# A change to a kernel

A Trainium2 kernel in raw Bass for eight cores. Each change is traced through the code before it is run; then its result is given, and at the end why.

## The inputs

From the reference program:

~~~python
kernel_name = 'mk_seq_preln_d1_jaxref_1024_4457af'
def setup_inputs(seed: int = 0):
    np.random.seed(seed)
    _w = jnp.asarray
    def _L0_attn_setup():
        import jax, jax.numpy as jnp
        import numpy as np
        from jax import lax
        DIM = 1024
        B, N = (4, 4096)
        def _rmsnorm(x, gamma):
            scale = jnp.asarray(x.shape[-1], x.dtype) ** 0.5
            norm = jnp.sqrt(jnp.sum(x * x, axis=-1, keepdims=True))
            return x / jnp.maximum(norm, 1e-12) * scale * gamma
        key = jax.random.key(seed)
        k1, k2 = jax.random.split(key)
        x = jax.random.normal(k1, (B, N, DIM), dtype=jnp.float32)
        w_qkva = jax.random.normal(k2, (3 * DIM, DIM), dtype=jnp.float32) * DIM ** (-0.5)
        gamma = jnp.ones((DIM,), dtype=jnp.float32)
        return {'x': x, 'w_qkva': w_qkva, 'gamma': gamma}
    _L0_attn_in = _L0_attn_setup()
    def _L0_ffn_setup():
        import jax, jax.numpy as jnp
        import numpy as np
        B, S, D, E, H = (4, 4096, 1024, 8, 128)
        key = jax.random.key(seed)
        ks = jax.random.split(key, 7)
        s_in = 1.0 / np.sqrt(D)
        s_h = 1.0 / np.sqrt(H)
        return {'x': jax.random.normal(ks[0], (B, S, D), dtype=jnp.float32), 'W1': jax.random.normal(ks[1], (E, D, H), dtype=jnp.float32) * s_in, 'b1': jax.random.normal(ks[2], (E, H), dtype=jnp.float32) * s_in, 'W2': jax.random.normal(ks[3], (E, H, D), dtype=jnp.float32) * s_h, 'b2': jax.random.normal(ks[4], (E, D), dtype=jnp.float32) * s_h, 'Wg': jax.random.normal(ks[5], (D, E), dtype=jnp.float32) * s_in, 'bg': jax.random.normal(ks[6], (E,), dtype=jnp.float32) * s_in}
    _L0_ffn_in = _L0_ffn_setup()
    _d = {
        "L0_attn_x": _L0_attn_in["x"],
        "L0_attn_w_qkva": _L0_attn_in["w_qkva"],
        "L0_attn_gamma": _L0_attn_in["gamma"],
        "L0_ffn_W1": _L0_ffn_in["W1"],
        "L0_ffn_b1": _L0_ffn_in["b1"],
        "L0_ffn_W2": _L0_ffn_in["W2"],
        "L0_ffn_b2": _L0_ffn_in["b2"],
        "L0_ffn_Wg": _L0_ffn_in["Wg"],
        "L0_ffn_bg": _L0_ffn_in["bg"],
    }
    _x0 = _d["L0_attn_x"]
    _d["L0_attn_x"] = jax.random.normal(jax.random.fold_in(jax.random.key(seed), 1), (8, 2048, 1024), dtype=_x0.dtype)
    del _x0
    return _d
~~~

## The kernel

This version passes the check below.

~~~python
import contextlib
import numpy as np
import concourse.bass as bass
import concourse.mybir as mybir
from concourse.bass_utils import run_bass_kernel_spmd
F32 = mybir.dt.float32
BF16 = mybir.dt.bfloat16
I32 = mybir.dt.int32
ALU = mybir.AluOpType
AF = mybir.ActivationFunctionType
AX = mybir.AxisListType
D = 1024
KC = 8
E = 8
H = 128
T = 2048
TC = 512
NCH = T // TC
NT = TC // 128
class Lane:
    def __init__(self, sem):
        self.sem = sem
        self.n = 0
        self.q = []
        self.met = {}
    def _waits(self, after):
        out = []
        for tok in after:
            if tok is None:
                continue
            sem, val = tok
            if self.met.get(sem, 0) < val:
                self.met[sem] = val
                out.append((sem, val))
        return out
    def do(self, fn, *after, tick=True):
        waits = self._waits(after)
        if tick:
            self.n += 1
        sem = self.sem
        def run(eng):
            for s, v in waits:
                eng.wait_ge(s, v)
            ins = fn(eng)
            if tick:
                ins.then_inc(sem, 1)
        self.q.append(run)
        return (sem, self.n)
    def dma(self, fn, chan, *after):
        waits = self._waits(after)
        chan.n += 16
        sem = chan.sem
        def run(eng):
            for s, v in waits:
                eng.wait_ge(s, v)
            fn(eng).then_inc(sem, 16)
        self.q.append(run)
        return (sem, chan.n)
    def wait(self, *after):
        waits = self._waits(after)
        def run(eng):
            for s, v in waits:
                eng.wait_ge(s, v)
        self.q.append(run)
class Chan:
    def __init__(self, sem):
        self.sem = sem
        self.n = 0
def build_program():
    nc = bass.Bass("TRN2", target_bir_lowering=False)
    din = lambda n, s: nc.dram_tensor(n, s, F32, kind="ExternalInput").ap()
    xd = din("xd", [NCH, 128, KC * TC])
    xt = din("xt", [NCH, 128, NT * D])
    wqd = din("wqd", [KC, 128, 3 * KC * 128])
    w1d = din("w1d", [128, E * KC * 128])
    w2d = din("w2d", [128, KC * E * 128])
    wgd = din("wgd", [128, KC * 128])
    b2d = din("b2d", [E, D])
    gamd = din("gamd", [128, KC])
    b1d = din("b1d", [32, E * H])
    nmd = din("nmd", [128, 1])
    bgd = din("bgd", [128, E])
    idd = din("idd", [128, 128])
    outd = nc.dram_tensor("outd", [NCH, 128, KC * TC], F32, kind="ExternalOutput").ap()
    gscr = nc.dram_tensor("gscr", [NCH, E, TC], BF16, kind="Internal").ap()
    stack = contextlib.ExitStack()
    with stack:
        sb = lambda n, s, dt: stack.enter_context(nc.sbuf_tensor(n, s, dt))
        wq = sb("wq", [128, KC, 3, KC, 128], BF16)
        w1 = sb("w1", [128, E, KC, 128], BF16)
        w2 = sb("w2", [128, KC, E, 128], BF16)
        wgx = sb("wgx", [128, KC, 128], BF16)
        w1b = sb("w1b", [128, E, 128], BF16)
        b2p = sb("b2p", [128, D], BF16)
        sele = sb("sele", [128, 128], BF16)
        selw = sb("selw", [128, 128], BF16)
        ones = sb("ones", [128, 128], BF16)
        ident = sb("ident", [128, 128], F32)
        identb = sb("identb", [128, 128], BF16)
        gam = sb("gam", [128, KC], F32)
        nm = sb("nm", [128, 1], F32)
        bgr = sb("bgr", [128, E], F32)
        wgs = sb("wgs", [128, E], F32)
        xb = [sb(f"xb{i}", [128, KC, TC], F32) for i in range(2)]
        xtok = sb("xtok", [128, NT, D], F32)
        xn = sb("xn", [128, NT, D], BF16)
        pb = [sb(f"pb{i}", [128, KC, TC], BF16) for i in range(3)]
        h1g = sb("h1g", [128, E, TC], BF16)
        grep = sb("grep", [128, E, TC], BF16)
        NSQ = 3
        sqr = [sb(f"sqr{i}", [128, TC], BF16) for i in range(NSQ)]
        asig = [sb(f"asig{i}", [128, TC], F32) for i in range(2)]
        NSC = 4
        sc = [sb(f"sc{i}", [128, TC], F32) for i in range(NSC)]
        rowsb = sb("rowsb", [128, TC], F32)
        gro = [sb(f"gro{i}", [128, TC], BF16) for i in range(2)]
        carry = sb("carry", [128, KC], F32)
        tm = sb("tm", [128, NT, 128], F32)
        tmi = sb("tmi", [128, NT, 10], F32)
        s8 = sb("s8", [128, NT, E], F32)
        u8 = sb("u8", [128, NT, E], F32)
        hi2 = sb("hi2", [128, NT, 2], BF16)
        vv = sb("vv", [128, NT], F32)
        aa = sb("aa", [128, NT], F32)
        bb = sb("bb", [128, NT], F32)
        rr = sb("rr", [128, NT], F32)
        r2 = sb("r2", [128, NT], F32)
        va = sb("va", [128, NT], F32)
        r1 = sb("r1", [128, NT], F32)
        nb1 = sb("nb1", [128, NT], F32)
        warm = sb("warm", [128, 2], F32)
        bst = sb("bst", [128, NT, 2, 6], F32)
        mv = sb("mv", [128, NT, 2], F32)
        h_of = [pb[0], pb[1], pb[1], pb[1]]
        xbf_of = [pb[2], pb[0], pb[2], pb[0]]
        ps = [stack.enter_context(nc.psum_tensor(f"ps{i}", [128, TC], F32)) for i in range(8)]
        NRING = 5
        psT = ps[7]
        psR = [ps[5], ps[6]]
        sem = lambda n: stack.enter_context(nc.semaphore(n))
        PE, ACT, DVE, POOL, SP = [Lane(sem(f"s_{n}")) for n in ("pe", "act", "dve", "pool", "sp")]
        chan = lambda n: Chan(sem(n))
        ms = {}
        ms["warm"] = DVE.do(lambda e: e.memset(warm[:], 1.0))
        ms["ones"] = POOL.do(lambda e: e.memset(ones[:], 1.0 / D))
        ms["se0"] = POOL.do(lambda e: e.memset(sele[:], 0.0))
        ms["sele"] = POOL.do(lambda e: e.memset(sele[:, 9:10], 1.0 / D), ms["se0"])
        ms["sw0"] = POOL.do(lambda e: e.memset(selw[:], 0.0))
        ms["selw"] = POOL.do(lambda e: e.memset(selw[:, 16:19], -1.0), ms["sw0"])
        ms["b2"] = POOL.do(lambda e: e.memset(b2p[:], 0.0))
        ms["tm"] = POOL.do(lambda e: e.memset(tm[:], 0.0))
        b1f = h1g[:].rearrange("p a b -> p (a b)").bitcast(F32)[:, 0:E * H]
        b1h = h1g[:, 4:6, :].rearrange("p a b -> p (a b)")
        ms["b1"] = POOL.do(lambda e: e.memset(b1f, 0.0))
        id_t = SP.dma(lambda e: e.dma_start(out=ident[:], in_=idd), chan("d_id"))
        xt_ch = [chan(f"d_xt{i}") for i in range(NT)]
        xt_t = {0: []}
        for i in range(NT):
            xt_t[0].append(SP.dma(lambda e, i=i: e.dma_start(
                out=xtok[:, i, :], in_=xt[0, :, i * D:(i + 1) * D]), xt_ch[i]))
        gam_t = SP.dma(lambda e: e.dma_start(out=gam[:], in_=gamd), chan("d_gam"))
        POOL.wait(xt_t[0][1])
        wq_t = [None] * KC
        def load_wq(j):
            if j == 0:
                wq_t[j] = [POOL.dma(lambda e, i=i: e.dma_start(
                    out=wq[:, 0, i], in_=wqd[0, :, i * 1024:(i + 1) * 1024]), chan(f"d_wq0{i}")) for i in range(3)]
            else:
                wq_t[j] = [POOL.dma(lambda e: e.dma_start(out=wq[:, j], in_=wqd[j]), chan(f"d_wq{j}"))] * 3
        load_wq(0)
        load_wq(1)
        wg_t = POOL.dma(lambda e: e.dma_start(out=wgx[:], in_=wgd), chan("d_wg"))
        for j in range(2, KC):
            load_wq(j)
        w1_t, w2_t = [], []
        for h in range(2):
            w1_t.append(POOL.dma(lambda e, h=h: e.dma_start(
                out=w1[:, 4 * h:4 * h + 4], in_=w1d[:, h * 4096:(h + 1) * 4096]), chan(f"d_w1{h}")))
        b2_t = POOL.dma(lambda e: e.dma_start(out=b2p[0:E, :], in_=b2d), chan("d_b2"), ms["b2"])
        for h in range(2):
            w2_t.append(POOL.dma(lambda e, h=h: e.dma_start(
                out=w2[:, 4 * h:4 * h + 4], in_=w2d[:, h * 4096:(h + 1) * 4096]), chan(f"d_w2{h}")))
        ring = {"i": 0}
        ring_free = [None] * NRING
        sc_i = {"i": 0}
        sc_free = [None] * NSC
        as_free = [None] * 2
        sq_i = {"i": 0}
        sq_free = [None] * NSQ
        psR_free = [None, None]
        gro_free = [[], []]
        xn_free = [None] * NT
        st = {"psT": None, "rowsb": None, "tm": ms["tm"], "grep": None, "h1g": None, "carry": [None] * KC}
        C = [dict(x2=[None] * KC, xbf=[None] * KC, h=[None] * KC, bn=[None] * NT, xn=[None] * NT,
                  h1g=[None] * E) for _ in range(NCH)]
        x_t = {c: [None] * KC for c in range(NCH)}
        def load_xd(c, q, *after):
            t = SP.dma(lambda e: e.dma_start(out=xb[c % 2][:, 2 * q:2 * q + 2, :],
                                             in_=xd[c, :, q * 1024:(q + 1) * 1024]), chan(f"d_xd{c}{q}"), *after)
            x_t[c][2 * q] = t
            x_t[c][2 * q + 1] = t
        def load_xt(c, i, *after):
            xt_t.setdefault(c, [None] * NT)[i] = SP.dma(lambda e: e.dma_start(
                out=xtok[:, i, :], in_=xt[c, :, i * D:(i + 1) * D]), xt_ch[i], C[c - 1]["xn"][i], *after)
        def ring_take():
            b = ring["i"] % NRING
            ring["i"] += 1
            return b
        def sc_take():
            b = sc_i["i"] % NSC
            sc_i["i"] += 1
            return b
        def newton(v, v_tok, out_ap, *out_after):
            t = DVE.do(lambda e: e.tensor_scalar(rr[:].bitcast(I32), v[:].bitcast(I32), 1, None,
                                                 ALU.arith_shift_right), v_tok)
            t = DVE.do(lambda e: e.tensor_scalar(rr[:].bitcast(I32), rr[:].bitcast(I32), -1.0, 1597463007.0,
                                                 ALU.mult, ALU.add), t)
            for it in range(3):
                t = DVE.do(lambda e: e.tensor_tensor(aa[:], rr[:], rr[:], ALU.mult), t)
                t = DVE.do(lambda e: e.scalar_tensor_tensor(bb[:], aa[:], -0.5, v[:], ALU.mult, ALU.mult), t)
                if it < 2:
                    t = DVE.do(lambda e: e.scalar_tensor_tensor(rr[:], bb[:], 1.5, rr[:], ALU.add, ALU.mult), t)
                else:
                    t = DVE.do(lambda e: e.scalar_tensor_tensor(out_ap, bb[:], 1.5, rr[:], ALU.add, ALU.mult),
                               t, *out_after)
                if it == 0:
                    yield t
            yield t
        def ln1_bn(c, i):
            for h in range(2):
                t = DVE.do(lambda e, h=h: e.bn_stats(bst[:, i, h, :], xtok[:, i, h * TC:(h + 1) * TC]), xt_t[c][i])
            C[c]["bn"][i] = DVE.do(lambda e: e.bn_aggr(mv[:, i, :], bst[:, i, :, :].rearrange("p a b -> p (a b)")), t)
        def ln1_small(c):
            t = DVE.do(lambda e: e.tensor_scalar_max(va[:], mv[:, :, 1], 9.765625e-33), C[c]["bn"][NT - 1])
            for t in newton(va, t, r1[:], C[c - 1]["xn"][NT - 1]):
                yield
            C[c]["r1"] = DVE.do(lambda e: e.scalar_tensor_tensor(nb1[:], mv[:, :, 0], -1.0, r1[:],
                                                                 ALU.mult, ALU.mult), t)
            yield
        def ln1_norm(c, i):
            C[c]["xn"][i] = ACT.do(lambda e: e.activation(xn[:, i, :], xtok[:, i, :], AF.Identity,
                                                          bias=nb1[:, i:i + 1], scale=r1[:, i:i + 1]),
                                   C[c]["r1"], xn_free[i])
        def ln1_turn(c, kp):
            b = ring_take()
            pbf = ps[b][:].bitcast(BF16)
            dst = h_of[c]
            for k in (2 * kp, 2 * kp + 1):
                for i in range(NT):
                    off = (k % 2) * TC + i * 128
                    t = PE.do(lambda e, k=k, i=i, off=off: e.matmul(
                        pbf[:, off:off + 128], xn[:, i, k * 128:(k + 1) * 128], identb[:],
                        start=True, stop=True, is_transpose=True),
                        C[c]["xn"][i], ms["identb"], ring_free[b] if (k % 2 == 0 and i == 0) else None,
                        tick=(k % 2 == 1 and i == NT - 1))
            for k in (2 * kp, 2 * kp + 1):
                ev = ACT.do(lambda e, k=k: e.activation(dst[:, k, :], pbf[:, (k % 2) * TC:(k % 2 + 1) * TC], AF.Copy,
                                                        scale=gam[:, k:k + 1]), t, gam_t,
                            C[c - 1].get("pe_q") if c >= 2 else None)
                C[c]["h"][k] = ev
            ring_free[b] = ev
            if kp == 3:
                for i in range(NT):
                    xn_free[i] = t
        def ln2_small(psT_tok):
            bc = lambda ap: ap.unsqueeze(2).broadcast_to([128, NT, E])
            t0 = DVE.do(lambda e: e.tensor_copy(tmi[:], psT[:].rearrange("p (t m) -> p t m", m=128)[:, :, 0:10]),
                        psT_tok)
            st["psT"] = t0
            t = DVE.do(lambda e: e.tensor_tensor(aa[:], tmi[:, :, 8], tmi[:, :, 8], ALU.mult), t0)
            t = DVE.do(lambda e: e.tensor_tensor(vv[:], tmi[:, :, 9], aa[:], ALU.subtract), t)
            t = DVE.do(lambda e: e.tensor_scalar(vv[:], vv[:], 0.0, 1e-5, ALU.max, ALU.add), t)
            u = DVE.do(lambda e: e.tensor_tensor(u8[:], wgs[:].unsqueeze(1).broadcast_to([128, NT, E]),
                                                 tmi[:, :, 8:9].broadcast_to([128, NT, E]), ALU.mult), wgs_tok)
            u = DVE.do(lambda e: e.tensor_tensor(s8[:], tmi[:, :, 0:8], u8[:], ALU.subtract), u)
            yield
            for r in newton(vv, t, r2[:]):
                yield
            t = DVE.do(lambda e: e.tensor_tensor(s8[:], s8[:], bc(r2[:]), ALU.mult), r, u)
            t = DVE.do(lambda e: e.tensor_tensor(s8[:], s8[:], bgr[:].unsqueeze(1).broadcast_to([128, NT, E]),
                                                 ALU.add), t, bg_t)
            t2 = DVE.do(lambda e: e.tensor_reduce(aa[:], s8[:], AX.X, ALU.max), t)
            t = DVE.do(lambda e: e.tensor_tensor(s8[:], s8[:], bc(aa[:]), ALU.subtract), t2)
            ex = ACT.do(lambda e: e.activation(u8[:], s8[:], AF.Exp), t)
            yield
            s = DVE.do(lambda e: e.tensor_tensor(vv[:], vv[:], r2[:], ALU.mult), r)
            h = DVE.do(lambda e: e.tensor_copy(hi2[:, :, 0], tmi[:, :, 8]))
            h2 = DVE.do(lambda e: e.tensor_copy(hi2[:, :, 1], vv[:]), s)
            for col, src in ((16, 0), (18, 0), (19, 1), (21, 1)):
                DVE.do(lambda e, col=col, src=src: e.tensor_copy(tm[:, :, col], hi2[:, :, src]), h2, st["tm"])
            DVE.do(lambda e: e.tensor_tensor(tm[:, :, 17], tmi[:, :, 8], hi2[:, :, 0], ALU.subtract), h2)
            DVE.do(lambda e: e.tensor_tensor(tm[:, :, 20], vv[:], hi2[:, :, 1], ALU.subtract), h2)
            yield
            s = DVE.do(lambda e: e.tensor_reduce(aa[:], u8[:], AX.X, ALU.add), ex)
            s = DVE.do(lambda e: e.reciprocal(bb[:], aa[:]), s)
            s = DVE.do(lambda e: e.tensor_tensor(tm[:, :, 0:8], u8[:], bc(bb[:]), ALU.mult), s, st["tm"])
            st["sm"] = DVE.do(lambda e: e.tensor_tensor(tm[:, :, 8:16], tm[:, :, 0:8], bc(r2[:]), ALU.mult), s)
            yield
        def cs_step(c, k):
            b = sq_i["i"] % NSQ
            sq_i["i"] += 1
            prior = {0: None, 1: C[0].get("pe_q"), 2: C[0].get("pe_h1"), 3: C[1].get("pe_h1")}[c]
            src = xb[c % 2][:, k, :]
            t1 = ACT.do(lambda e: e.activation(xbf_of[c][:, k, :], src, AF.Copy), C[c]["x2"][k], prior)
            t2 = ACT.do(lambda e: e.activation(sqr[b][:], src, AF.Square), C[c]["x2"][k], sq_free[b])
            C[c]["xbf"][k] = t1
            C[c].setdefault("cs", {})[k] = (b, t1, t2)
        def rows_step(c, k):
            bank = c % 2
            b, t1, t2 = C[c]["cs"][k]
            PE.do(lambda e: e.matmul(psR[bank][:], wgx[:, k, :], xbf_of[c][:, k, :], start=(k == 0), stop=False),
                  t1, psR_free[bank] if k == 0 else None, wg_t, tick=False)
            t = PE.do(lambda e: e.matmul(psR[bank][:], sele[:], sqr[b][:], start=False, stop=(k == KC - 1)),
                      t2, ms["sele"])
            sq_free[b] = t
            C[c]["rows"] = t
        def rows_out(c):
            t = ACT.do(lambda e: e.activation(rowsb[:], psR[c % 2][:], AF.Copy), C[c]["rows"], st["rowsb"])
            psR_free[c % 2] = t
            C[c]["rowsb"] = t
        def fwd_transposes(c):
            for i in range(NT):
                t = PE.do(lambda e, i=i: e.matmul(psT[:, i * 128:(i + 1) * 128], rowsb[:, i * 128:(i + 1) * 128],
                                                  ident[:], start=True, stop=True, is_transpose=True),
                          C[c]["rowsb"], st["psT"], id_t, tick=(i == NT - 1))
            st["rowsb"] = t
            C[c]["fwd"] = t
        bounce_ch = {n: chan(f"d_b{n}") for n in ("go", "gi")}
        def back(c):
            for i in range(NT):
                t = PE.do(lambda e, i=i: e.matmul(psT[:, i * 128:(i + 1) * 128], tm[:, i, :],
                                                  ident[:], start=True, stop=True, is_transpose=True),
                          st["psT"], st["sm"], id_t, tick=(i == NT - 1))
            st["tm"] = t
            gb = gro[c % 2]
            ta = ACT.do(lambda e: e.activation(gb[:], psT[:], AF.Copy), t, *gro_free[c % 2])
            st["psT"] = ta
            C[c]["gro"] = ta
            go = SP.dma(lambda e: e.dma_start(out=gscr[c], in_=gb[E:2 * E, :]), bounce_ch["go"], ta)
            C[c]["gi"] = SP.dma(lambda e: e.dma_start(out=grep[:], in_=gscr[c].partition_broadcast(128)),
                                bounce_ch["gi"], go, st["grep"])
            gro_free[c % 2] = [go]
        wt = ACT.do(lambda e: e.activation(warm[:, 1:2], warm[:, 0:1], AF.Sqrt), ms["warm"])
        ms["identb"] = ACT.do(lambda e: e.activation(identb[:], ident[:], AF.Copy), id_t)
        turn_bank = [psT, psR[0], psR[1], ps[4]]
        def head_stats(i):
            ln1_bn(0, i)
            t = DVE.do(lambda e: e.tensor_scalar_max(va[:, i:i + 1], mv[:, i, 1:2], 9.765625e-33), C[0]["bn"][i])
            C[0].setdefault("sd", {})[i] = ACT.do(lambda e: e.activation(vv[:, i:i + 1], va[:, i:i + 1], AF.Sqrt), t, wt)
        def head_norm(i):
            t = DVE.do(lambda e: e.reciprocal(r1[:, i:i + 1], vv[:, i:i + 1]), C[0]["sd"][i])
            C[0]["r1"] = DVE.do(lambda e: e.scalar_tensor_tensor(nb1[:, i:i + 1], mv[:, i, 0:1], -1.0, r1[:, i:i + 1],
                                                                 ALU.mult, ALU.mult), t)
            ln1_norm(0, i)
        def head_turn(i):
            pbf = turn_bank[i][:].bitcast(BF16)
            for k in range(KC):
                t = PE.do(lambda e, k=k: e.matmul(pbf[:, k * 128:(k + 1) * 128], xn[:, i, k * 128:(k + 1) * 128],
                                                  identb[:], start=True, stop=True, is_transpose=True),
                          C[0]["xn"][i], ms["identb"], tick=(k == KC - 1))
            xn_free[i] = t
            ev = DVE.do(lambda e: e.tensor_tensor(
                h_of[0][:, :, i * 128:(i + 1) * 128], pbf.rearrange("p (k t) -> p k t", t=128),
                gam[:].unsqueeze(2).broadcast_to([128, KC, 128]), ALU.mult), t, gam_t)
            return ev
        head_stats(0)
        head_stats(1)
        head_norm(0)
        head_stats(2)
        head_norm(1)
        e0 = head_turn(0)
        head_stats(3)
        head_norm(2)
        e1 = head_turn(1)
        head_norm(3)
        e2 = head_turn(2)
        e3 = head_turn(3)
        st["psT"], psR_free[0], psR_free[1], ring_free[4] = e0, e1, e2, e3
        C[0]["h"] = [e3] * KC
        load_xd(0, 0)
        load_xt(1, 0, wq_t[0][2])
        load_xt(1, 1, wq_t[1][0])
        load_xd(0, 1)
        load_xt(1, 2, wq_t[2][0])
        load_xd(0, 2)
        load_xt(1, 3, wq_t[3][0])
        load_xd(0, 3)
        bg_t = SP.dma(lambda e: e.dma_start(out=bgr[:], in_=bgd), chan("d_bg"))
        nm_t = SP.dma(lambda e: e.dma_start(out=nm[:], in_=nmd), chan("d_nm"))
        b1_t = SP.dma(lambda e: e.dma_start(out=b1f[0:32, :], in_=b1d), chan("d_b1"), ms["b1"])
        wgs_tok = None
        def gate_sums():
            for k in range(KC):
                t = PE.do(lambda e, k=k: e.matmul(psT[:, 0:E], ones[:], wgx[:, k, 0:E], start=(k == 0),
                                                  stop=(k == KC - 1)), wg_t, ms["ones"], st["psT"], tick=(k == KC - 1))
            t = DVE.do(lambda e: e.tensor_scalar_mul(wgs[:], psT[:, 0:E], float(D)), t)
            st["psT"] = t
            return t
        w1b_tok = [None, None]
        def w1_sums(h):
            b = ring_take()
            for k in range(KC):
                t = PE.do(lambda e, k=k: e.matmul(ps[b][:], selw[:], w1[:, 4 * h:4 * h + 4, k, :], start=(k == 0),
                                                  stop=(k == KC - 1)),
                          w1_t[h], ms["selw"], ring_free[b] if k == 0 else None, tick=(k == KC - 1))
            sl = slice(h * 512, (h + 1) * 512)
            t = DVE.do(lambda e: e.tensor_tensor(b1f[:, sl], ps[b][:], b1f[:, sl], ALU.add), t, b1_t)
            ring_free[b] = t
            t = DVE.do(lambda e: e.tensor_copy(b1h[:, sl], b1f[:, sl]), t)
            w1b_tok[h] = DVE.do(lambda e: e.scalar_tensor_tensor(
                w1b[:, 4 * h:4 * h + 4, :].rearrange("p a b -> p (a b)"), b1h[:, sl], nm[:, 0:1], b1f[:, sl],
                ALU.mult, ALU.add), t, nm_t)
            st["h1g"] = w1b_tok[h]
        def phase_a(c, hooks):
            h = C[c]["h"]
            hbc = h_of[c]
            xc = xb[c % 2]
            def hook(key):
                for fn in hooks.get(key, []):
                    fn()
            def group(j):
                banks = [ring_take() for _ in range(3)]
                ba, bk, bq = banks
                mm = [None] * 3
                def proj(i):
                    for k in range(KC):
                        mm[i] = PE.do(lambda e, k=k: e.matmul(
                            ps[banks[i]][:], wq[:, j, i, k, :], hbc[:, k, :], start=(k == 0),
                            stop=(k == KC - 1)), h[k] if j == 0 else None, wq_t[j][i],
                            ring_free[banks[i]] if k == 0 else None, tick=(k == KC - 1))
                proj(0)
                asl = j % 2
                sg = ACT.do(lambda e: e.activation(asig[asl][:], ps[ba][:], AF.Sigmoid), mm[0], as_free[asl])
                ring_free[ba] = sg
                hook((j, 0))
                proj(1)
                s = sc_take()
                init = 0.0 if c == 0 else carry[:, j:j + 1]
                sn = DVE.do(lambda e: e.tensor_tensor_scan(sc[s][:], asig[asl][:], ps[bk][:], init,
                                                           ALU.mult, ALU.add),
                            sg, mm[1], sc_free[s], st["carry"][j])
                as_free[asl] = sn
                ring_free[bk] = sn
                cy = DVE.do(lambda e: e.tensor_copy(carry[:, j:j + 1], sc[s][:, TC - 1:TC]), sn)
                st["carry"][j] = cy
                hook((j, 1))
                proj(2)
                at = DVE.do(lambda e: e.tensor_tensor(sc[s][:], ps[bq][:], sc[s][:], ALU.mult), mm[2], cy)
                ring_free[bq] = at
                x2 = POOL.do(lambda e: e.tensor_tensor(xc[:, j, :], xc[:, j, :], sc[s][:], ALU.add),
                             at, x_t[c][j])
                sc_free[s] = x2
                C[c]["x2"][j] = x2
                if j == KC - 1:
                    C[c]["pe_q"] = mm[2]
                hook((j, 2))
            for j in range(KC):
                group(j)
        def phase_f(c, hooks):
            def hook(key):
                for fn in hooks.get(key, []):
                    fn()
            xc = xb[c % 2]
            gb = gro[c % 2]
            def expert(e_):
                b = ring_take()
                for k in range(KC):
                    PE.do(lambda e, k=k: e.matmul(ps[b][:], w1[:, e_, k, :], xbf_of[c][:, k, :],
                                                  start=(k == 0), stop=False),
                          C[c]["xbf"][k] if e_ == 0 else None, w1_t[e_ // 4],
                          ring_free[b] if k == 0 else None, tick=False)
                t = PE.do(lambda e: e.matmul(ps[b][:], w1b[:, e_, :], gb[:], start=False, stop=True),
                          C[c]["gro"], w1b_tok[e_ // 4])
                mt = DVE.do(lambda e: e.scalar_tensor_tensor(h1g[:, e_, :], ps[b][:], 0.0, grep[:, e_, :],
                                                             ALU.max, ALU.mult), t, C[c]["gi"], st["h1g"])
                ring_free[b] = mt
                C[c]["h1g"][e_] = mt
                C[c]["pe_h1"] = t
                if e_ == E - 1:
                    st["grep"] = mt
                hook(("h", e_))
            sts = [chan(f"d_st{c}{q}") for q in range(4)]
            step = 2 if c < NCH - 1 else 1
            C[c]["st"] = {}
            def outtile(d):
                b = ring_take()
                PE.do(lambda e: e.matmul(ps[b][:], b2p[:, d * 128:(d + 1) * 128], gb[:], start=True, stop=False),
                      C[c]["gro"], b2_t, ring_free[b], tick=False)
                for e_ in range(E):
                    t = PE.do(lambda e, e_=e_: e.matmul(ps[b][:], w2[:, d, e_, :], h1g[:, e_, :],
                                                        start=False, stop=(e_ == E - 1)),
                              C[c]["h1g"][e_], w2_t[d // 4], tick=(e_ == E - 1))
                o = DVE.do(lambda e: e.tensor_tensor(xc[:, d, :], ps[b][:], xc[:, d, :], ALU.add), t,
                           C[c]["cs"][d][1], C[c]["cs"][d][2])
                ring_free[b] = o
                if d % step == step - 1:
                    lo = d - step + 1
                    C[c]["st"][d // 2] = SP.dma(lambda e: e.dma_start(
                        out=outd[c, :, lo * TC:(d + 1) * TC], in_=xc[:, lo:d + 1, :]), sts[d // 2], o)
                if d == KC - 1:
                    st["h1g"] = t
                    gro_free[c % 2].append(t)
                if d % 2 == 1 and d > 2 and c + 2 < NCH:
                    load_xd(c + 2, d // 2 - 1, C[c]["st"][d // 2 - 1])
                hook(("y", d))
            for e_ in range(E):
                expert(e_)
            for d in range(KC):
                outtile(d)
            if c + 2 < NCH:
                load_xd(c + 2, 3, C[c]["st"][3])
        def add(hooks, key, fn):
            hooks.setdefault(key, []).append(fn)
        def slices(hooks, gen_fn, keys):
            box = {}
            def first():
                box["g"] = gen_fn()
                next(box["g"])
            add(hooks, keys[0], first)
            for key in keys[1:]:
                add(hooks, key, lambda: next(box["g"], None))
            add(hooks, keys[-1], lambda: [None for _ in box["g"]])
        def stat_hooks(hooks, c):
            for k in range(KC - 1):
                add(hooks, (k + 1, 2), lambda k=k: cs_step(c, k))
                add(hooks, (k + 1, 2), lambda k=k: rows_step(c, k))
        def ln2_hooks(hooks, c, p):
            add(hooks, p[0], lambda: cs_step(c, KC - 1))
            add(hooks, p[1], lambda: rows_step(c, KC - 1))
            add(hooks, p[1], lambda: rows_out(c))
            add(hooks, p[2], lambda: fwd_transposes(c))
            slices(hooks, lambda: ln2_small(C[c]["fwd"]), p[3:9])
            add(hooks, p[9], lambda: back(c))
        A_PLACES = [(0, 2), (1, 0), (1, 1), (1, 1), (1, 2), (2, 1), (2, 2), (3, 2), (4, 1), (5, 0)]
        F_PLACES = [("h", 0), ("h", 1), ("h", 2), ("h", 2), ("h", 3), ("h", 4), ("h", 5), ("h", 7), ("y", 0), ("y", 1)]
        hk = {}
        stat_hooks(hk, 0)
        add(hk, (1, 2), lambda: gate.update(t=gate_sums()))
        gate = {}
        for n, i in ((2, 0), (3, 1), (4, 2), (5, 3)):
            add(hk, (n, 2), lambda i=i: ln1_bn(1, i))
        slices(hk, lambda: ln1_small(1), [(5, 2), (5, 2), (6, 1)])
        for p, i in (((6, 1), 0), ((6, 1), 1), ((6, 2), 2), ((6, 2), 3)):
            add(hk, p, lambda i=i: ln1_norm(1, i))
        for kp, p in enumerate([(7, 0), (7, 1), (7, 1), (7, 2)]):
            add(hk, p, lambda kp=kp: ln1_turn(1, kp))
        phase_a(0, hk)
        wgs_tok = gate["t"]
        for i in range(NT):
            load_xd(1, i, wq_t[6 + i // 2][0])
        for i in range(NT):
            load_xt(2, i)
        hk = {}
        ln2_hooks(hk, 0, A_PLACES)
        stat_hooks(hk, 1)
        for n, i in ((5, 0), (6, 1), (6, 2), (7, 3)):
            add(hk, (n, 1), lambda i=i: ln1_bn(2, i))
        add(hk, (6, 0), lambda: w1_sums(0))
        add(hk, (7, 0), lambda: w1_sums(1))
        phase_a(1, hk)
        def norm_hooks(hooks, c):
            slices(hooks, lambda: ln1_small(c), [("h", 0), ("h", 1), ("h", 2)])
            for n in range(NT):
                add(hooks, ("h", n + 3), lambda n=n: ln1_norm(c, n))
            for kp in range(4):
                add(hooks, ("y", kp + 1), lambda kp=kp: ln1_turn(c, kp))
        hk = {}
        norm_hooks(hk, 2)
        phase_f(0, hk)
        for i in range(NT):
            load_xt(3, i)
        hk = {}
        ln2_hooks(hk, 1, A_PLACES)
        stat_hooks(hk, 2)
        for n, i in ((4, 0), (5, 1), (6, 2), (7, 3)):
            add(hk, (n, 1), lambda i=i: ln1_bn(3, i))
        phase_a(2, hk)
        hk = {}
        norm_hooks(hk, 3)
        phase_f(1, hk)
        hk = {}
        ln2_hooks(hk, 2, A_PLACES)
        stat_hooks(hk, 3)
        phase_a(3, hk)
        hk = {}
        ln2_hooks(hk, 3, F_PLACES)
        phase_f(2, hk)
        phase_f(3, {})
        SP.wait(*[t for c in range(NCH) for t in C[c]["st"].values()])
        block = stack.enter_context(nc.Block())
        def put(lane):
            def body(eng):
                for fn in lane.q:
                    fn(eng)
            return body
        block.sync(put(SP))
        block.gpsimd(put(POOL))
        block.scalar(put(ACT))
        block.vector(put(DVE))
        block.tensor(put(PE))
    return nc
_NC = {}
def _get_nc():
    if "nc" not in _NC:
        _NC["nc"] = build_program()
    return _NC["nc"]
def kernel(L0_attn_x, L0_attn_w_qkva, L0_attn_gamma, L0_ffn_W1, L0_ffn_b1,
           L0_ffn_W2, L0_ffn_b2, L0_ffn_Wg, L0_ffn_bg):
    x = np.asarray(L0_attn_x, dtype=np.float32)
    nb = x.shape[0]
    wq = np.asarray(L0_attn_w_qkva, dtype=np.float32)
    wqr = wq.reshape(3, KC, 128, KC, 128)[[2, 1, 0]].transpose(1, 4, 0, 3, 2)
    w1 = np.asarray(L0_ffn_W1, dtype=np.float32).reshape(E, KC, 128, H).transpose(2, 0, 1, 3)
    w2 = np.asarray(L0_ffn_W2, dtype=np.float32).reshape(E, H, KC, 128).transpose(1, 2, 0, 3)
    wg = np.zeros((128, KC, 128), dtype=np.float32)
    wg[:, :, 0:E] = np.asarray(L0_ffn_Wg, dtype=np.float32).reshape(KC, 128, E).transpose(1, 0, 2)
    wg[:, :, E] = 1.0 / D
    b1r = np.zeros((32, E * H), dtype=np.float32)
    b1r[19:22] = np.asarray(L0_ffn_b1, dtype=np.float32).reshape(1, E * H)
    nmd = np.zeros((128, 1), dtype=np.float32)
    nmd[18] = -1.0
    nmd[21] = -1.0
    shared = {
        "wqd": np.ascontiguousarray(wqr).reshape(KC, 128, 3 * KC * 128),
        "w1d": np.ascontiguousarray(w1).reshape(128, E * KC * 128),
        "w2d": np.ascontiguousarray(w2).reshape(128, KC * E * 128),
        "wgd": wg.reshape(128, KC * 128),
        "b2d": np.ascontiguousarray(np.asarray(L0_ffn_b2, dtype=np.float32)),
        "gamd": np.ascontiguousarray(np.asarray(L0_attn_gamma, dtype=np.float32).reshape(KC, 128).T),
        "b1d": b1r,
        "nmd": nmd,
        "bgd": np.ascontiguousarray(np.broadcast_to(np.asarray(L0_ffn_bg, dtype=np.float32), (128, E))),
        "idd": np.eye(128, dtype=np.float32),
    }
    in_maps = []
    for b in range(nb):
        m = dict(shared)
        xc = x[b].reshape(NCH, TC, KC, 128)
        m["xd"] = np.ascontiguousarray(xc.transpose(0, 3, 2, 1)).reshape(NCH, 128, KC * TC)
        xq = x[b].reshape(NCH, NT, 128, D)
        m["xt"] = np.ascontiguousarray(xq.transpose(0, 2, 1, 3)).reshape(NCH, 128, NT * D)
        in_maps.append(m)
    res = run_bass_kernel_spmd(_get_nc(), in_maps, core_ids=list(range(nb)))
    out = np.empty((nb, T, D), dtype=np.float32)
    for b in range(nb):
        o = res.results[b]["outd"].reshape(NCH, 128, KC, TC)
        out[b] = o.transpose(0, 3, 2, 1).reshape(T, D)
    return out
~~~

## The check

Each version is built for the chip and then run in the instruction-level simulator with its race detector on. The run must end, and the outputs must be finite and agree with the reference within bounds. A version can fail by a data race, a semaphore race, a deadlock, NaN or inf, wrong values, a read of memory that it has not written, or a refusal by the build. The simulator fills memory that was never written with NaN and refuses most reads of bytes that still belong to an earlier tile.

## Change 1, to the kernel above

~~~diff
--- before.py
+++ after.py
@@ -74,7 +74,7 @@
     wqd = din("wqd", [KC, 128, 3 * KC * 128])
     w1d = din("w1d", [128, E * KC * 128])
     w2d = din("w2d", [128, KC * E * 128])
-    wgd = din("wgd", [128, KC * 128])
+    wgd = din("wgd", [128, KC * 16])
     b2d = din("b2d", [E, D])
     gamd = din("gamd", [128, KC])
     b1d = din("b1d", [32, E * H])
@@ -98,6 +98,7 @@
         ident = sb("ident", [128, 128], F32)
         identb = sb("identb", [128, 128], BF16)
         gam = sb("gam", [128, KC], F32)
+        wgf = sb("wgf", [128, KC, 16], F32)
         nm = sb("nm", [128, 1], F32)
         bgr = sb("bgr", [128, E], F32)
         wgs = sb("wgs", [128, E], F32)
@@ -152,34 +153,19 @@
         b1f = h1g[:].rearrange("p a b -> p (a b)").bitcast(F32)[:, 0:E * H]
         b1h = h1g[:, 4:6, :].rearrange("p a b -> p (a b)")
         ms["b1"] = POOL.do(lambda e: e.memset(b1f, 0.0))
-        id_t = SP.dma(lambda e: e.dma_start(out=ident[:], in_=idd), chan("d_id"))
+        ms["wgx"] = POOL.do(lambda e: e.memset(wgx[:], 0.0))
+        ms["junk"] = DVE.do(lambda e: e.memset(grep[:, 0, :], 0.0))
         xt_ch = [chan(f"d_xt{i}") for i in range(NT)]
         xt_t = {0: []}
         for i in range(NT):
             xt_t[0].append(SP.dma(lambda e, i=i: e.dma_start(
                 out=xtok[:, i, :], in_=xt[0, :, i * D:(i + 1) * D]), xt_ch[i]))
+        id_t = SP.dma(lambda e: e.dma_start(out=ident[:], in_=idd), chan("d_id"))
         gam_t = SP.dma(lambda e: e.dma_start(out=gam[:], in_=gamd), chan("d_gam"))
-        POOL.wait(xt_t[0][1])
-        wq_t = [None] * KC
-        def load_wq(j):
-            if j == 0:
-                wq_t[j] = [POOL.dma(lambda e, i=i: e.dma_start(
-                    out=wq[:, 0, i], in_=wqd[0, :, i * 1024:(i + 1) * 1024]), chan(f"d_wq0{i}")) for i in range(3)]
-            else:
-                wq_t[j] = [POOL.dma(lambda e: e.dma_start(out=wq[:, j], in_=wqd[j]), chan(f"d_wq{j}"))] * 3
-        load_wq(0)
-        load_wq(1)
-        wg_t = POOL.dma(lambda e: e.dma_start(out=wgx[:], in_=wgd), chan("d_wg"))
-        for j in range(2, KC):
-            load_wq(j)
-        w1_t, w2_t = [], []
-        for h in range(2):
-            w1_t.append(POOL.dma(lambda e, h=h: e.dma_start(
-                out=w1[:, 4 * h:4 * h + 4], in_=w1d[:, h * 4096:(h + 1) * 4096]), chan(f"d_w1{h}")))
-        b2_t = POOL.dma(lambda e: e.dma_start(out=b2p[0:E, :], in_=b2d), chan("d_b2"), ms["b2"])
-        for h in range(2):
-            w2_t.append(POOL.dma(lambda e, h=h: e.dma_start(
-                out=w2[:, 4 * h:4 * h + 4], in_=w2d[:, h * 4096:(h + 1) * 4096]), chan(f"d_w2{h}")))
+        wgf_t = SP.dma(lambda e: e.dma_start(out=wgf[:].rearrange("p a b -> p (a b)"), in_=wgd), chan("d_wg"))
+        bg_t = SP.dma(lambda e: e.dma_start(out=bgr[:], in_=bgd), chan("d_bg"))
+        nm_t = SP.dma(lambda e: e.dma_start(out=nm[:], in_=nmd), chan("d_nm"))
+        b1_t = SP.dma(lambda e: e.dma_start(out=b1f[0:32, :], in_=b1d), chan("d_b1"), ms["b1"])
         ring = {"i": 0}
         ring_free = [None] * NRING
         sc_i = {"i": 0}
@@ -194,14 +180,15 @@
         C = [dict(x2=[None] * KC, xbf=[None] * KC, h=[None] * KC, bn=[None] * NT, xn=[None] * NT,
                   h1g=[None] * E) for _ in range(NCH)]
         x_t = {c: [None] * KC for c in range(NCH)}
-        def load_xd(c, q, *after):
-            t = SP.dma(lambda e: e.dma_start(out=xb[c % 2][:, 2 * q:2 * q + 2, :],
+        def load_xd(c, q, *after, lane=None):
+            t = (lane or SP).dma(lambda e: e.dma_start(out=xb[c % 2][:, 2 * q:2 * q + 2, :],
                                              in_=xd[c, :, q * 1024:(q + 1) * 1024]), chan(f"d_xd{c}{q}"), *after)
             x_t[c][2 * q] = t
             x_t[c][2 * q + 1] = t
-        def load_xt(c, i, *after):
-            xt_t.setdefault(c, [None] * NT)[i] = SP.dma(lambda e: e.dma_start(
-                out=xtok[:, i, :], in_=xt[c, :, i * D:(i + 1) * D]), xt_ch[i], C[c - 1]["xn"][i], *after)
+        def load_xt(c, i, *after, lane=None):
+            xt_t.setdefault(c, [None] * NT)[i] = (lane or SP).dma(lambda e: e.dma_start(
+                out=xtok[:, i, :], in_=xt[c, :, i * D:(i + 1) * D]),
+                xt_ch[i] if lane is None else chan(f"d_xtp{i}"), C[c - 1]["xn"][i], *after)
         def ring_take():
             b = ring["i"] % NRING
             ring["i"] += 1
@@ -281,8 +268,8 @@
                                                  ALU.add), t, bg_t)
             t2 = DVE.do(lambda e: e.tensor_reduce(aa[:], s8[:], AX.X, ALU.max), t)
             t = DVE.do(lambda e: e.tensor_tensor(s8[:], s8[:], bc(aa[:]), ALU.subtract), t2)
+            yield
             ex = ACT.do(lambda e: e.activation(u8[:], s8[:], AF.Exp), t)
-            yield
             s = DVE.do(lambda e: e.tensor_tensor(vv[:], vv[:], r2[:], ALU.mult), r)
             h = DVE.do(lambda e: e.tensor_copy(hi2[:, :, 0], tmi[:, :, 8]))
             h2 = DVE.do(lambda e: e.tensor_copy(hi2[:, :, 1], vv[:]), s)
@@ -343,6 +330,10 @@
         wt = ACT.do(lambda e: e.activation(warm[:, 1:2], warm[:, 0:1], AF.Sqrt), ms["warm"])
         ms["identb"] = ACT.do(lambda e: e.activation(identb[:], ident[:], AF.Copy), id_t)
         turn_bank = [psT, psR[0], psR[1], ps[4]]
+        def idle_mm(n):
+            for _ in range(n):
+                PE.do(lambda e: e.matmul(ps[3][:], grep[:, 0, 0:128], grep[:, 0, :], start=True, stop=True),
+                      ms["junk"], tick=False)
         def head_stats(i):
             ln1_bn(0, i)
             t = DVE.do(lambda e: e.tensor_scalar_max(va[:, i:i + 1], mv[:, i, 1:2], 9.765625e-33), C[0]["bn"][i])
@@ -353,41 +344,81 @@
                                                                  ALU.mult, ALU.mult), t)
             ln1_norm(0, i)
         def head_turn(i):
-            pbf = turn_bank[i][:].bitcast(BF16)
-            for k in range(KC):
-                t = PE.do(lambda e, k=k: e.matmul(pbf[:, k * 128:(k + 1) * 128], xn[:, i, k * 128:(k + 1) * 128],
-                                                  identb[:], start=True, stop=True, is_transpose=True),
-                          C[0]["xn"][i], ms["identb"], tick=(k == KC - 1))
+            for k in (0, 2, 1, 3, 4, 6, 5, 7):
+                off = (k % 4 // 2) * TC + i * 128
+                t = PE.do(lambda e, k=k, off=off: e.matmul(
+                    turn_bank[k // 4 * 2 + k % 2][:].bitcast(BF16)[:, off:off + 128], xn[:, i, k * 128:(k + 1) * 128],
+                    identb[:], start=True, stop=True, is_transpose=True),
+                    C[0]["xn"][i], ms["identb"], tick=(i == NT - 1 or k == KC - 1))
+                if i == NT - 1:
+                    C[0].setdefault("turn", {})[k] = t
             xn_free[i] = t
-            ev = DVE.do(lambda e: e.tensor_tensor(
-                h_of[0][:, :, i * 128:(i + 1) * 128], pbf.rearrange("p (k t) -> p k t", t=128),
-                gam[:].unsqueeze(2).broadcast_to([128, KC, 128]), ALU.mult), t, gam_t)
-            return ev
+        idle_mm(28)
         head_stats(0)
         head_stats(1)
         head_norm(0)
+        head_turn(0)
+        idle_mm(3)
         head_stats(2)
         head_norm(1)
-        e0 = head_turn(0)
+        head_turn(1)
+        idle_mm(3)
         head_stats(3)
         head_norm(2)
-        e1 = head_turn(1)
+        head_turn(2)
+        idle_mm(3)
         head_norm(3)
-        e2 = head_turn(2)
-        e3 = head_turn(3)
-        st["psT"], psR_free[0], psR_free[1], ring_free[4] = e0, e1, e2, e3
-        C[0]["h"] = [e3] * KC
-        load_xd(0, 0)
-        load_xt(1, 0, wq_t[0][2])
-        load_xt(1, 1, wq_t[1][0])
-        load_xd(0, 1)
-        load_xt(1, 2, wq_t[2][0])
-        load_xd(0, 2)
-        load_xt(1, 3, wq_t[3][0])
-        load_xd(0, 3)
-        bg_t = SP.dma(lambda e: e.dma_start(out=bgr[:], in_=bgd), chan("d_bg"))
-        nm_t = SP.dma(lambda e: e.dma_start(out=nm[:], in_=nmd), chan("d_nm"))
-        b1_t = SP.dma(lambda e: e.dma_start(out=b1f[0:32, :], in_=b1d), chan("d_b1"), ms["b1"])
+        head_turn(3)
+        for k in range(KC):
+            off = (k % 4 // 2) * TC
+            src = turn_bank[k // 4 * 2 + k % 2][:].bitcast(BF16)[:, off:off + TC]
+            if k % 2 == 0:
+                C[0]["h"][k] = DVE.do(lambda e, k=k, src=src: e.tensor_scalar_mul(h_of[0][:, k, :], src, gam[:, k:k + 1]),
+                                      C[0]["turn"][k | 2], gam_t)
+            else:
+                C[0]["h"][k] = ACT.do(lambda e, k=k, src=src: e.activation(h_of[0][:, k, :], src, AF.Copy,
+                                                                           scale=gam[:, k:k + 1]),
+                                      C[0]["turn"][k | 2], gam_t)
+        st["psT"], psR_free[0], psR_free[1], ring_free[4] = [C[0]["h"][k] for k in (2, 3, 6, 7)]
+        POOL.wait(xt_t[0][1])
+        wq_t = [None] * KC
+        def load_wq(j):
+            if j == 0:
+                wq_t[j] = [POOL.dma(lambda e, i=i: e.dma_start(
+                    out=wq[:, 0, i], in_=wqd[0, :, i * 1024:(i + 1) * 1024]), chan(f"d_wq0{i}")) for i in range(3)]
+            else:
+                wq_t[j] = [POOL.dma(lambda e: e.dma_start(out=wq[:, j], in_=wqd[j]), chan(f"d_wq{j}"))] * 3
+        load_wq(0)
+        load_xd(0, 0, lane=POOL)
+        load_wq(1)
+        load_wq(2)
+        wg_t = POOL.do(lambda e: e.tensor_copy(wgx[:, :, 0:16], wgf[:]), wgf_t, ms["wgx"])
+        load_xt(1, 0, lane=POOL)
+        load_xd(0, 1, lane=POOL)
+        load_xt(1, 1, lane=POOL)
+        load_wq(3)
+        load_xt(1, 2, lane=POOL)
+        load_wq(4)
+        load_xt(1, 3, lane=POOL)
+        load_xd(0, 2, lane=POOL)
+        load_wq(5)
+        load_wq(6)
+        load_xd(0, 3, lane=POOL)
+        load_wq(7)
+        load_xd(1, 0, lane=POOL)
+        load_xd(1, 1, lane=POOL)
+        w1_t, w2_t = [], []
+        def load_w1(h):
+            w1_t.append(POOL.dma(lambda e: e.dma_start(
+                out=w1[:, 4 * h:4 * h + 4], in_=w1d[:, h * 4096:(h + 1) * 4096]), chan(f"d_w1{h}")))
+        load_w1(0)
+        load_xd(1, 2, lane=POOL)
+        load_w1(1)
+        load_xd(1, 3, lane=POOL)
+        b2_t = POOL.dma(lambda e: e.dma_start(out=b2p[0:E, :], in_=b2d), chan("d_b2"), ms["b2"])
+        for h in range(2):
+            w2_t.append(POOL.dma(lambda e, h=h: e.dma_start(
+                out=w2[:, 4 * h:4 * h + 4], in_=w2d[:, h * 4096:(h + 1) * 4096]), chan(f"d_w2{h}")))
         wgs_tok = None
         def gate_sums():
             for k in range(KC):
@@ -523,7 +554,7 @@
         def stat_hooks(hooks, c):
             for k in range(KC - 1):
                 add(hooks, (k + 1, 2), lambda k=k: cs_step(c, k))
-                add(hooks, (k + 1, 2), lambda k=k: rows_step(c, k))
+                add(hooks, (k + 2, 0) if k < KC - 2 else (k + 1, 2), lambda k=k: rows_step(c, k))
         def ln2_hooks(hooks, c, p):
             add(hooks, p[0], lambda: cs_step(c, KC - 1))
             add(hooks, p[1], lambda: rows_step(c, KC - 1))
@@ -531,39 +562,37 @@
             add(hooks, p[2], lambda: fwd_transposes(c))
             slices(hooks, lambda: ln2_small(C[c]["fwd"]), p[3:9])
             add(hooks, p[9], lambda: back(c))
-        A_PLACES = [(0, 2), (1, 0), (1, 1), (1, 1), (1, 2), (2, 1), (2, 2), (3, 2), (4, 1), (5, 0)]
-        F_PLACES = [("h", 0), ("h", 1), ("h", 2), ("h", 2), ("h", 3), ("h", 4), ("h", 5), ("h", 7), ("y", 0), ("y", 1)]
+        A_PLACES = [(0, 2), (1, 0), (1, 2), (1, 2), (2, 2), (3, 2), (4, 0), (4, 2), (5, 0), (5, 2)]
+        F_PLACES = [("h", 0), ("h", 1), ("h", 2), ("h", 2), ("h", 3), ("h", 4), ("h", 6), ("h", 7), ("y", 0), ("y", 1)]
         hk = {}
         stat_hooks(hk, 0)
-        add(hk, (1, 2), lambda: gate.update(t=gate_sums()))
         gate = {}
-        for n, i in ((2, 0), (3, 1), (4, 2), (5, 3)):
-            add(hk, (n, 2), lambda i=i: ln1_bn(1, i))
-        slices(hk, lambda: ln1_small(1), [(5, 2), (5, 2), (6, 1)])
+        for n in range(NT):
+            add(hk, (n + 1, 2), lambda n=n: ln1_bn(1, n))
+        slices(hk, lambda: ln1_small(1), [(5, 2), (5, 2), (6, 0)])
         for p, i in (((6, 1), 0), ((6, 1), 1), ((6, 2), 2), ((6, 2), 3)):
             add(hk, p, lambda i=i: ln1_norm(1, i))
-        for kp, p in enumerate([(7, 0), (7, 1), (7, 1), (7, 2)]):
+        add(hk, (6, 0), lambda: gate.update(t=gate_sums()))
+        for kp, p in enumerate([(7, 0), (7, 1), (7, 2), (7, 2)]):
             add(hk, p, lambda kp=kp: ln1_turn(1, kp))
         phase_a(0, hk)
         wgs_tok = gate["t"]
-        for i in range(NT):
-            load_xd(1, i, wq_t[6 + i // 2][0])
         for i in range(NT):
             load_xt(2, i)
         hk = {}
         ln2_hooks(hk, 0, A_PLACES)
         stat_hooks(hk, 1)
-        for n, i in ((5, 0), (6, 1), (6, 2), (7, 3)):
-            add(hk, (n, 1), lambda i=i: ln1_bn(2, i))
-        add(hk, (6, 0), lambda: w1_sums(0))
-        add(hk, (7, 0), lambda: w1_sums(1))
+        add(hk, (6, 2), lambda: w1_sums(0))
+        add(hk, (7, 2), lambda: w1_sums(1))
         phase_a(1, hk)
         def norm_hooks(hooks, c):
-            slices(hooks, lambda: ln1_small(c), [("h", 0), ("h", 1), ("h", 2)])
             for n in range(NT):
-                add(hooks, ("h", n + 3), lambda n=n: ln1_norm(c, n))
+                add(hooks, ("h", n), lambda n=n: ln1_bn(c, n))
+            slices(hooks, lambda: ln1_small(c), [("h", 4), ("h", 5), ("h", 6)])
+            for n in range(NT):
+                add(hooks, ("h", 7) if n < 2 else ("y", 0), lambda n=n: ln1_norm(c, n))
             for kp in range(4):
-                add(hooks, ("y", kp + 1), lambda kp=kp: ln1_turn(c, kp))
+                add(hooks, ("y", kp + 3), lambda kp=kp: ln1_turn(c, kp))
         hk = {}
         norm_hooks(hk, 2)
         phase_f(0, hk)
@@ -572,8 +601,6 @@
         hk = {}
         ln2_hooks(hk, 1, A_PLACES)
         stat_hooks(hk, 2)
-        for n, i in ((4, 0), (5, 1), (6, 2), (7, 3)):
-            add(hk, (n, 1), lambda i=i: ln1_bn(3, i))
         phase_a(2, hk)
         hk = {}
         norm_hooks(hk, 3)
@@ -612,7 +639,7 @@
     wqr = wq.reshape(3, KC, 128, KC, 128)[[2, 1, 0]].transpose(1, 4, 0, 3, 2)
     w1 = np.asarray(L0_ffn_W1, dtype=np.float32).reshape(E, KC, 128, H).transpose(2, 0, 1, 3)
     w2 = np.asarray(L0_ffn_W2, dtype=np.float32).reshape(E, H, KC, 128).transpose(1, 2, 0, 3)
-    wg = np.zeros((128, KC, 128), dtype=np.float32)
+    wg = np.zeros((128, KC, 16), dtype=np.float32)
     wg[:, :, 0:E] = np.asarray(L0_ffn_Wg, dtype=np.float32).reshape(KC, 128, E).transpose(1, 0, 2)
     wg[:, :, E] = 1.0 / D
     b1r = np.zeros((32, E * H), dtype=np.float32)
@@ -624,7 +651,7 @@
         "wqd": np.ascontiguousarray(wqr).reshape(KC, 128, 3 * KC * 128),
         "w1d": np.ascontiguousarray(w1).reshape(128, E * KC * 128),
         "w2d": np.ascontiguousarray(w2).reshape(128, KC * E * 128),
-        "wgd": wg.reshape(128, KC * 128),
+        "wgd": wg.reshape(128, KC * 16),
         "b2d": np.ascontiguousarray(np.asarray(L0_ffn_b2, dtype=np.float32)),
         "gamd": np.ascontiguousarray(np.asarray(L0_attn_gamma, dtype=np.float32).reshape(KC, 128).T),
         "b1d": b1r,
~~~

### Trace

1. The hunks in order.
- `wgd` shrinks to `KC * 16` columns, on the host too; new SBUF `wgf` [128, 8, 16] F32.
- New memsets: `wgx` on POOL, `grep[:, 0, :]` on DVE (`ms["junk"]`). `id_t` moves behind the `xt` loads; `wgf_t`, `bg_t`, `nm_t`, `b1_t` go early on SP.
- `load_xd` and `load_xt` take a `lane`; POOL loads of `xtok` use semaphores `d_xtp{i}`.
- `ln2_small`: a `yield` moves ahead of the Exp.
- `idle_mm`: matmuls from `grep[:, 0]` into `ps[3]`, no tick.
- `head_turn`: new layout over `psT`, `psR[0]`, `psR[1]`, `ps[4]`; DVE and ACT evacuate per k.
- Weight, `xd(0)`, `xd(1)`, `xt(1)` loads move to POOL; `wg_t` becomes a POOL copy.
- Hook places change for `rows_step`, ln2, `ln1_*`, `gate_sums`, `w1_sums`.

2. Gate weights. `wgf` adds 8·16·4 = 512 bytes per partition, so the total needs forming. Weights: 49152 + 16384 + 16384 + 3·2048 = 88064. `xb` 32768, `xtok` 16384, `xn` 8192, `pb` 24576, `h1g` and `grep` 16384: 98304. `sqr` 3072, `asig` 4096, `sc` 8192, `rowsb` 2048, `gro` 2048, `tm` 2048: 21504. Constants and small tiles stay under 2.6 KiB, `wgf` included. The sum is about 210400, against about 208 KiB usable, so about 2.5 KiB remain. `wg_t` waits on `wgf_t` and `ms["wgx"]`; `rows_step` and `gate_sums` wait on `wg_t`. Columns 16..127 of `wgx` come from the memset. The copy is SBUF to SBUF, legal on GpSimd.

3. `head_turn` banks. Bank index `k // 4 * 2 + k % 2`, offset `(k % 4 // 2) * TC`: k=0,2 go to `psT` at 0 and 512; k=1,3 to `psR[0]`; k=4,6 to `psR[1]`; k=5,7 to `ps[4]`. The largest offset is 512 + 384 + 128 = 1024 bf16, exactly one bank. Can a reader meet a PE write in its bank? In order (0,2,1,3,4,6,5,7) the last writer of each bank is k=2,3,6,7, and readers wait on `turn[k | 2]`: 0→2, 1→3, 4→6, 5→7. For i=3 every matmul ticks. The Trainium skill (PSUM — Partial Sum Buffer) states that matmuls complete in program order, so these tokens cover i=0..2. Even k (DVE) reads `psT` and `psR[1]`, odd k (ACT) reads `psR[0]` and `ps[4]`; no bank has two readers. The release tokens `h[2], h[3], h[6], h[7]` match the banks, and `proj(0)` at j=0 waits on each `h[k]`.

4. `idle_mm`. It reads `grep[:, 0]` after `ms["junk"]`. `ps[3]` is next written by `proj(0)` of group 1 (banks 3, 4, 0) with `start=True`, on PE and in order. Does the `gi` DMA overwrite `grep` under these reads? It waits on `go`, which waits on `ta`, which waits on a much later PE tick. The chain covers it.

5. POOL queue. `load_xt(1, i)` waits on `C[0]["xn"][i]` from ACT in the head, which needs only SP loads. `xn(0,i)` follows `r1` and so the `bn_stats` reads of `xtok`. No cycle forms. `xb[1]` is fresh for `xd(1)`, and `x2` waits on `x_t[c][j]`. `xt_ch[i]` now counts 16 (c=0), 32 (c=2), 48 (c=3), each load issued after the former landed; `d_xtp{i}` is used once.

6. `rows_step` and the three `sqr` slots. `rows(k)` runs at (k+2, 0), before `cs(k+3)` at (k+4, 2). At (7,0) `rows(5)`, at (7,2) `cs(6)`, `rows(6)`; k=7 at (0,2) and (1,0) of the next phase, with `cs(c+1, 0)` at (1,2). At most one slot is pending, so `sq_free[b]` is always current. `rows(c+1, 0)` waits on `psR_free[bank]`.

7. `ln2_small` slices. Segments: first part, newton a, newton b, softmax up to subtract, Exp plus hi/lo, final. `p[3:9]` gives six calls, and the drain at `p[8]` finds only the end. `st["sm"]` is set at (5,0) before `back` at (5,2); in F it is set at ("y",0) before ("y",1). The Exp writes `u8` after `t`, which follows `u`. The reduce waits on `ex`.

8. Chunk 1 norm in `phase_a(0)`. `ln1_bn(1, n)` at (1..4, 2) waits on `xt_t[1][n]`. It rewrites `mv` after the head reads. DVE has already waited on its own later tokens: `at` waits on `cy`, `cy` on `sn`. `ln1_small(1)` ends at (6,0), before `ln1_norm` at (6,1), and its `r1` write waits on `C[0]["xn"][3]`. `ln1_turn(1, kp)` takes ring banks: group 7 has takes 21..23 = banks 1, 2, 3; the turns take 4, 0, 1, 2. Bank 1 was released by `sg`, bank 2 by `sn`, both already set. `gate_sums` at (6,0) waits on `st["psT"]` = `h[2]` and is traced before `wgs_tok = gate["t"]`.

9. `w1_sums` now follows `back(0)`, at (6,2) and (7,2). Phase 0 used 24 + 4 = 28 takes. In phase 1 group 6 has takes 46..48 = banks 1, 2, 3, and the sum takes bank 4. Group 7 has banks 0, 1, 2, and the sum takes bank 3, released by `at` of group 6. `st["h1g"] = w1b_tok[1]` is set before expert 0 writes `h1g`.

10. `norm_hooks` in `phase_f(0)` and `phase_f(1)`. `ln1_bn(2, n)` waits on `xt_t[2][n]`. Do `aa`, `bb`, `rr` collide with `ln2_small`? That ends at (5,0) of the preceding A phase, and ln2 for chunk 3 runs in `phase_f(2)`, which has no norm hooks. At ("h",6) `C[c]["r1"]` is set, before the norm at ("h",7) and ("y",0), which waits on `xn_free[i]`. The turns at ("y",3..6) write `pb[1]` after `C[c-1]["pe_q"]`. `load_xt(3, i)` is traced after `phase_f(0)`, when `C[2]["xn"]` is set.

11. Ring order with turns in F. Out tile d takes a bank, DVE `o` releases it, and the turn takes the next one and waits on `ring_free[b]`, a token of an instruction traced earlier. Every wait refers to an earlier traced instruction, so the queues cannot form a cycle. `b1_t` on SP waits only on the POOL memset, which precedes `POOL.wait(xt_t[0][1])`.

12. Removed waits. The `wq_t` waits on `load_xt` and `load_xd` paced bandwidth and guarded no shared bytes. `bg_t`, `nm_t`, `b1_t` keep their consumers' waits.

13. Weighing. No certain fault was found. The riskiest new access is the split evacuation of the four head banks by DVE and ACT while PE still transposes. It is closed by `C[0]["turn"][k | 2]` and the parity split of banks. Smaller risks remain: the SBUF margin of about 2.5 KiB before alignment, and the `xtok` loads issued from POOL. The forecast is that the version passes.

Verdict before the run: it passes the check (chance of passing: 77 in 100).

### Result

The version passed the check. It also gave the right result on a Trainium2 chip.

## Why change 1 passed

A near version failed with a data race:

~~~text
PsumBankConflict: PSUM bank conflict (core 0): DVE READ(ps7) and the earlier PE WRITE(ps7) both use PSUM bank 7, partitions 0-31, and nothing orders them: the earlier instruction is PE instruction #64 and engine DVE is only synchronized with PE instructions through #62.
Prior Instruction I-1503 :  PE Matmult out=[dt.bfloat16@ps7_set+896:[[1024, 128], [1, 128]]] in=[dt.bfloat16@identb_set:[[128, 128], [1, 128]], dt.bfloat16@xn_set+3328:[[4096, 128], [1, 128]]] start_tensor_calc=True stop_tensor_calc=True is_transpose=True tile_size=(128, 128) tile_position=(0, 0)  update:S[s_pe]++1
[cut]
~~~

From that version to this one:

~~~diff
--- before.py
+++ after.py
@@ -345,5 +345,5 @@
             ln1_norm(0, i)
         def head_turn(i):
-            for k in range(KC):
+            for k in (0, 2, 1, 3, 4, 6, 5, 7):
                 off = (k % 4 // 2) * TC + i * 128
                 t = PE.do(lambda e, k=k, off=off: e.matmul(
@@ -375,9 +375,9 @@
             if k % 2 == 0:
                 C[0]["h"][k] = DVE.do(lambda e, k=k, src=src: e.tensor_scalar_mul(h_of[0][:, k, :], src, gam[:, k:k + 1]),
-                                      C[0]["turn"][k], gam_t)
+                                      C[0]["turn"][k | 2], gam_t)
             else:
                 C[0]["h"][k] = ACT.do(lambda e, k=k, src=src: e.activation(h_of[0][:, k, :], src, AF.Copy,
                                                                            scale=gam[:, k:k + 1]),
-                                      C[0]["turn"][k], gam_t)
+                                      C[0]["turn"][k | 2], gam_t)
         st["psT"], psR_free[0], psR_free[1], ring_free[4] = [C[0]["h"][k] for k in (2, 3, 6, 7)]
         POOL.wait(xt_t[0][1])
~~~

The weakest place is the evacuation of the head transposes, where two values of k share one PSUM bank. The Trainium skill (PSUM — Partial Sum Buffer) gives the rule: two engines on one bank × quadrant collide even at disjoint columns. The message agrees.

In the near version the write is `ps7_set+896` from `xn_set+3328`. Since 896 = 512 + 3·128 and 3328 = 3·1024 + 2·128, it is k=2, i=3 into `psT`. PE issues 28 + 3·(8 + 3) = 61 matmuls before `head_turn(3)`. Under `range(KC)`, k=0 is #62 and k=2 is #64. The reader is the DVE `tensor_scalar_mul` for k=0, which waited on `C[0]["turn"][k]`, that is #62; the next DVE read of `psT`, for k=2, waited on #64 itself. It reads bf16 columns 0..511 while PE may still write 896..1023 of the same bank.

`C[0]["turn"][k | 2]` closes this: 0→2, 1→3, 4→6, 5→7, the last writer of each bank. The same page states that matmuls complete in program order, so the token covers i=0..2. Even k on DVE and odd k on ACT keep one reading engine per bank. Both orders of k leave the same last writers, so the wait alone should suffice (not run).

The trace in hindsight. Step 3 decided it: it mapped each k to its bank and matched `turn[k | 2]` to the last writer, which is the line the near version lacks.

Step 2 is false in "Constants and small tiles stay under 2.6 KiB": they add to 2972 bytes, 2.9 KiB. The total is 210844, not "about 210400", and about 2,000 bytes remain of about 212,800, not "about 2.5 KiB"; step 13 repeats that margin. Step 1 is false in "Weight, `xd(0)`, `xd(1)`, `xt(1)` loads move to POOL" as far as the weights go: the removed lines already issued them with `POOL.dma`. The step also estimated these tiles instead of adding them and left alignment open. The successful build settles the space doubt, and the passing check and the chip run showed no fault in the POOL loads of `xtok`.

To carry over. When a change packs several matmul outputs into one PSUM bank and evacuates them piece by piece, check that each reader waits on the last PE write into that bank, not only on the write of its own columns, and that no two engines read one bank unordered.
